# A change to a kernel

A Trainium2 kernel in raw Bass. Each change is traced through the code before it is run; then its result is given, and at the end why.

## The inputs

From the reference program:

~~~python
kernel_name = 'mk_gnn_preln_d1_gnn_r8_c4ee98'
_drawn_inputs = setup_inputs
def setup_inputs(seed: int=0):
    np.random.seed(seed)
    _w = jnp.asarray
    def _rec_inputs():
        import jax
        import jax.numpy as jnp
        _gk = jax.random.key(seed)
        x = -0.000202 + 1 * jax.random.normal(jax.random.fold_in(_gk, 1), (6250, 128), jnp.float32)
        src = jax.random.randint(jax.random.fold_in(_gk, 2), (200000,), 0, 6250, jnp.int32)
        dst = jnp.minimum((6250 * jax.random.uniform(jax.random.fold_in(_gk, 3), (200000,)) ** 2.0).astype(jnp.int32), 49999)
        _o = jnp.argsort(dst, stable=True)
        src = src[_o]
        dst = dst[_o]
        edge_attr_4 = -0.000107899 + 1.00008 * jax.random.normal(jax.random.fold_in(_gk, 11), (200000, 4), jnp.float32)
        edge_attr_8 = jax.random.uniform(jax.random.fold_in(_gk, 12), (200000, 8), jnp.float32, 0.0, 1)
        return (x, src, dst, edge_attr_4, edge_attr_8)
    x, src, dst, edge_attr_4, edge_attr_8 = _rec_inputs()
    def _L0_gnn_setup():
        import jax, jax.numpy as jnp
        import numpy as np
        MUL = 32
        N_NODES = 6250
        N_EDGES = 100000
        R3 = np.sqrt(3.0).astype(np.float32)
        key = jax.random.key(seed)
        ks = jax.random.split(key, 12)
        inp = {}
        inp['node_feats'] = jax.random.normal(ks[0], (N_NODES, 4 * MUL), dtype=jnp.float32)
        inp['edge_attrs'] = jax.random.normal(ks[1], (N_EDGES, 4), dtype=jnp.float32)
        inp['edge_feats'] = jax.random.uniform(ks[2], (N_EDGES, 8), dtype=jnp.float32)
        inp['edge_index'] = jax.random.randint(ks[3], (2, N_EDGES), 0, N_NODES)
        inp['W_up_s'] = jax.random.normal(ks[4], (MUL, MUL), dtype=jnp.float32)
        inp['W_up_v'] = jax.random.normal(ks[5], (MUL, MUL), dtype=jnp.float32)
        inp['A1'] = jax.random.normal(ks[6], (8, 64), dtype=jnp.float32) / np.sqrt(8.0)
        inp['b1'] = jnp.zeros((64,), dtype=jnp.float32)
        inp['A2'] = jax.random.normal(ks[7], (64, 64), dtype=jnp.float32) / np.sqrt(64.0)
        inp['b2'] = jnp.zeros((64,), dtype=jnp.float32)
        inp['A3'] = jax.random.normal(ks[8], (64, 4 * MUL), dtype=jnp.float32) * (10.0 * np.sqrt(6.0 / (64 + 4 * MUL)))
        inp['W_out_s'] = jax.random.normal(ks[9], (2 * MUL, MUL), dtype=jnp.float32)
        inp['W_out_v'] = jax.random.normal(ks[10], (2 * MUL, MUL), dtype=jnp.float32)
        return inp
    _L0_gnn_all = _L0_gnn_setup()
    _L0_gnn_in = {k: v for k, v in _L0_gnn_all.items() if k in ('W_up_s', 'W_up_v', 'A1', 'b1', 'A2', 'b2', 'A3', 'W_out_s', 'W_out_v')}
    del _L0_gnn_all
    return {'x': x, 'src': src, 'dst': dst, 'edge_attr_4': edge_attr_4, 'edge_attr_8': edge_attr_8, 'L0_gnn_W_up_s': _L0_gnn_in['W_up_s'], 'L0_gnn_W_up_v': _L0_gnn_in['W_up_v'], 'L0_gnn_A1': _L0_gnn_in['A1'], 'L0_gnn_b1': _L0_gnn_in['b1'], 'L0_gnn_A2': _L0_gnn_in['A2'], 'L0_gnn_b2': _L0_gnn_in['b2'], 'L0_gnn_A3': _L0_gnn_in['A3'], 'L0_gnn_W_out_s': _L0_gnn_in['W_out_s'], 'L0_gnn_W_out_v': _L0_gnn_in['W_out_v']}
def setup_inputs(seed=0):
    import zlib
    import numpy as np
    out = dict(_drawn_inputs(seed))
    spreads = {'L0_gnn_b1': (0.0, 0.1), 'L0_gnn_b2': (0.0, 0.1)}
    factors = {}
    for name, (base, spread) in spreads.items():
        noise = np.random.default_rng([zlib.crc32(name.encode()), seed]).standard_normal(out[name].shape)
        drawn = base * np.exp(spread * noise) if base else spread * noise
        out[name] = jnp.asarray(drawn.astype(out[name].dtype))
    for name, factor in factors.items():
        out[name] = (out[name] * factor).astype(out[name].dtype)
    return out
~~~

## The kernel

This version passes the check below. Parts that the changes do not touch are left out, as marked.

~~~python
from contextlib import ExitStack
import numpy as np
import concourse.bass as bass
from concourse import mybir
F32, I32 = mybir.dt.float32, mybir.dt.int32
ALU, ACT, AX = mybir.AluOpType, mybir.ActivationFunctionType, mybir.AxisListType
P = 128
MUL = 32
F = 4 * MUL
HID = 64
EF = 8
N_NODES, N_EDGES = 6250, 200000
NT = -(-N_NODES // P)
NPAD = NT * P
CT = 7
NCH = NT // CT
PIECES = [(0, 4), (4, 3)]
GROUP = 2 * P
QT = 4
QUADS = 4
OW = QT
TILES = QT * QUADS
BLOCK = TILES * P
BODY = 4
QB = BODY * QUADS
NB = -(-N_EDGES // (BLOCK * 2)) * 2
NJ = -(-NB // BODY)
NBP = NJ * BODY
LAST_QUADS = (NB - (NJ - 1) * BODY) * QUADS
LAST_OCTS = LAST_QUADS // 2
LAST_BLOCKS = LAST_QUADS // QUADS
RING = 2 * QUADS
HBUF = 2
NW = NB * BLOCK // GROUP
HT = TILES // 2
EPAD = NBP * BLOCK
W = 32
GP = 112
XW = NPAD + W
MAX_ROUNDS = NPAD // W + 1
PICK_SLOT = QT * RING - 1
SINGLE_SLOT = PICK_SLOT + 1
SINGLE_PART = P // BODY
PICKS = QB // RING
PICK_STEPS = 6
PICK_LAG = RING - PICK_STEPS
PICK_BLOCKS = [NT * c // PICK_STEPS for c in range(PICK_STEPS + 1)]
SLOTS = 2
MSG_SLOTS = 4
HOT_SLOTS = 4
OCTS = QB // 2
CH = 2 * F
OUT_LAG = 2
EPS = 1e-5
MLP_HALF = HT * P // 2
EF_ROWS = 48
MLP_WEIGHT_LOADS = 4
OCT_EDGES = 2 * QT * P
LAST_EDGES = N_EDGES - (NJ - 1) * BODY * BLOCK
MSG_CREDIT = RING
SCATTER_CREDIT = MSG_SLOTS
W_CREDIT = RING
SUMS_CREDIT = 2
TURN_CREDIT = 2
OUT_CREDIT = 2
ADD_CREDIT = 2 * OW
SRC_CREDIT = 16
PICKED_CREDIT = 1
PAIR_CREDIT = 1
def quad_tiles(p):
    o, half = divmod(p, 2)
    begins = [o * OCT_EDGES + w * GROUP + half * P for w in range(OW)]
    return sum(b < LAST_EDGES for b in begins)
def quad_gathers(p):
    if p == QB - 1:
        return QT - 2
    return QT - 1 if p % RING == RING - 1 else QT
def quad_slot(p):
    return QT * (p % RING) + (1 if p == QB - 1 else 0)
def gnn_layer_kernel(nc, x, xT, src, dst, dst_groups, picks, singles, attr, efT, W_up, A1, A2, A3, biases, W_out, outT):
    table = nc.dram_tensor("node_table", (NPAD, F), F32, kind="Internal").ap()
    starts_dram = nc.dram_tensor("window_starts", (1, NW), F32, kind="Internal").ap()
    spans_dram = nc.dram_tensor("window_spans", (1, NW), F32, kind="Internal").ap()
    ctx = ExitStack()
    with ctx:
        def sb(name, shape, dt=F32):
            return ctx.enter_context(nc.sbuf_tensor(name, shape, dt))
        def pb(name, shape):
            return ctx.enter_context(nc.psum_tensor(name, shape, F32))
        def sem(name):
            return ctx.enter_context(nc.semaphore(name))
        xT_sb = sb("xT_sb", [P, XW])
        center = sb("center", [P, P])
        w_up = sb("w_up", [F, F])
# ... lines 95 to 98 left out
        w_out = sb("w_out", [P, 2, F])
        identity = sb("identity", [P, P])
# ... lines 101 to 119 left out
        scaled_eps = sb("scaled_eps", [P, 1])
        std = sb("std", [P, NT])
        rstd = sb("rstd", [P, NT])
        rows = sb("rows", [P, SINGLE_SLOT + 1, F])
        msgs = sb("msgs", [P, MSG_SLOTS, QT, 2, F])
        onehot = sb("onehot", [P, HOT_SLOTS, HT, 4, W])
        rel = sb("rel", [P, HT])
        sums = sb("sums", [P, 2, CH + F])
# ... lines 128 to 136 left out
        src_in = sb("src_in", [P, BODY, TILES], I32)
        x_sb = sb("x_sb", [P, NT, F])
        tab_sb = sb("tab_sb", [P, NT, F])
        pick = x_sb
        relu_c = msgs[:].rearrange("p a b c d -> p (a b c d)")[:, 0:2 * CT * P].rearrange("p (b n) -> p b n", b=2)
        dst_g = h2[:].rearrange("p a b c -> p (a b c)")[0:GP, 0:NW // GP * GROUP].bitcast(I32).rearrange("p (g e) -> p g e", e=GROUP)
        ps_mlp = pb("ps_mlp", [P, 2, MLP_HALF])
        psw = pb("psw", [P, 2, 512])
        edge_w = psw[:].rearrange("p a b -> p (a b)")[:, QT * F // 2:QT * F // 2 + QT * F]
# ... lines 146 to 154 left out
        src_first = sem("src_first")
# ... lines 156 to 160 left out
        out_loaded = sem("out_loaded")
        center_built = sem("center_built")
        identity_built = sem("identity_built")
# ... lines 164 to 176 left out
        rounds_step = sem("rounds_step")
        edge_zeroed = sem("edge_zeroed")
        out_scaled = sem("out_scaled")
        round_step = sem("round_step")
        ef_loaded = [sem(f"ef_loaded{b}") for b in range(BODY)]
        attr_loaded = [sem(f"attr_loaded{b}") for b in range(BODY)]
        src_loaded = [sem(f"src_loaded{b}") for b in range(BODY)]
        gathered = [sem(f"gathered{p}") for p in range(QB)]
# ... lines 185 to 213 left out
        with nc.Block() as block:
            @block.sync
            def _(sp):
                for b in range(BODY):
                    sp.dma_start(src_in[:, b, :], src[b, :, :]).then_inc(src_first, 16)
                for c in range(NCH):
                    cols = slice(c * CT * P, (c + 1) * CT * P)
                    sp.dma_start(xT_sb[:, cols], xT[:, cols]).then_inc(xT_loaded[c], 16)
                    sp.dma_start(x_sb[:, c * CT:(c + 1) * CT, :],
                                 x[cols, :].rearrange("(t p) f -> p t f", p=P)).then_inc(x_loaded[c], 16)
                    if c == 1:
                        sp.dma_start(dst_g, dst_groups).then_inc(dst_loaded, 16)
                for c in range(NCH):
                    for k, (t0, nt) in enumerate(PIECES):
                        t = c * CT + t0
                        sp.wait_ge(table_piece[k], c + 1)
                        sp.dma_start(table[t * P:(t + nt) * P, :].rearrange("(t p) f -> p t f", p=P),
                                     tab_sb[:, t:t + nt, :]).then_inc(table_stored, 16)
                    if c == 1:
                        sp.wait_ge(groups_reduced, 3)
                        sp.dma_start(starts_dram.rearrange("a (p g) -> (a p) g", p=GP),
                                     group_stats[:, 0, :]).then_inc(groups_stored, 16)
                        sp.dma_start(spans_dram.rearrange("a (p g) -> (a p) g", p=GP),
                                     group_span[:, :]).then_inc(groups_stored, 16)
                sp.wait_ge(src_first, 16 * BODY)
            @block.gpsimd
            def _(pool):
                def variance(c):
                    pool.wait_ge(bn_done, c + 1)
                    n = slice(c * CT, (c + 1) * CT)
                    pool.tensor_tensor(mean_gap[:, n], bn[:, n, 1], bn[:, n, 4], ALU.subtract).then_inc(stats_step, 1)
                    pool.tensor_tensor(m2_sum[:, n], bn[:, n, 2], bn[:, n, 5], ALU.add).then_inc(stats_step, 1)
                    pool.wait_ge(stats_step, 5 * c + 1)
                    pool.tensor_tensor(gap_sq[:, n], mean_gap[:, n], mean_gap[:, n], ALU.mult).then_inc(stats_step, 1)
                    pool.wait_ge(stats_step, 5 * c + 3)
                    pool.tensor_scalar(gap_sq[:, n], gap_sq[:, n], F / 4.0, None, ALU.mult).then_inc(stats_step, 1)
                    pool.wait_ge(stats_step, 5 * c + 4)
                    pool.tensor_tensor(var_sum[:, n], gap_sq[:, n], m2_sum[:, n], ALU.add).then_inc(stats_step, 1)
                pool.memset(center[:, :], -1.0 / P).then_inc(center_built, 1)
                pool.wait_ge(center_built, 1)
                pool.affine_select(out=center[:, :], in_=center[:, :], compare_op=ALU.not_equal, fill=1.0 - 1.0 / P,
                                   base=0, pattern=[[-1, P]], channel_multiplier=1).then_inc(center_built, 1)
                pool.memset(identity[:, :], 0.0).then_inc(identity_built, 1)
                pool.wait_ge(identity_built, 1)
                pool.affine_select(out=identity[:, :], in_=identity[:, :], compare_op=ALU.not_equal, fill=1.0,
                                   base=0, pattern=[[-1, P]], channel_multiplier=1).then_inc(identity_built, 1)
                pool.iota(iota_i[:, :], pattern=[[1, W]], base=0, channel_multiplier=0).then_inc(iota_built, 1)
                pool.iota(node_i[:, :], pattern=[[P, NT]], base=0, channel_multiplier=1).then_inc(iota_built, 1)
                pool.memset(offset[:, :], 0.0).then_inc(iota_built, 1)
                pool.memset(scaled_eps[:, :], MUL * EPS).then_inc(iota_built, 1)
                pool.memset(xT_sb[:, NPAD:XW], 0.0).then_inc(edge_zeroed, 1)
                for c in range(NCH):
                    variance(c)
                pool.wait_ge(groups_stored, 32)
                pool.dma_start(span_row[:, :], spans_dram).then_inc(groups_back, 16)
                pool.dma_start(start_row[:, :], starts_dram).then_inc(groups_back, 16)
                pool.dma_start(start_all[:, :], starts_dram.broadcast_to([P, NW])).then_inc(groups_back, 16)
                pool.wait_ge(out_loaded, 16)
                pool.tensor_scalar(w_out[:, :, :], w_out[:, :, :], 0.1 * (2.0 * MUL) ** -0.5, None,
                                   ALU.mult).then_inc(out_scaled, 1)
                pool.wait_ge(out_scaled, 1)
                s3 = slice(3 * MUL, 4 * MUL)
                pool.tensor_scalar(w_out[s3, 1, 0:MUL], w_out[s3, 1, 0:MUL], 3.0 ** -0.5, None,
                                   ALU.mult).then_inc(out_scaled, 1)
                pool.wait_ge(out_scaled, 2)
                pool.wait_ge(identity_built, 2)
                pool.wait_ge(edge_zeroed, 1)
            @block.scalar
            def _(act):
                act.dma_start(w_up[:, :], W_up).then_inc(up_loaded, 16)
                act.dma_start(a1_bd[:, :], A1).then_inc(mlp_loaded, 16)
                act.dma_start(a2_bd[:, :], A2).then_inc(mlp_loaded, 16)
                act.dma_start(a3_bd[:, :], A3).then_inc(mlp_loaded, 16)
                act.dma_start(biases_sb[:, :], biases).then_inc(mlp_loaded, 16)
                act.dma_start(w_out[:, :, :], W_out).then_inc(out_loaded, 16)
                act.wait_ge(iota_built, 4)
                act.activation(warm[:, :], offset[:, :], ACT.Sqrt)
                def relu(c):
                    for k, (t0, nt) in enumerate(PIECES):
                        act.wait_ge(centered, 2 * c + k + 1)
                        if c >= 2:
                            act.wait_ge(up_done, 2 * (c - 2) + k + 1)
                        act.activation(relu_c[:, c % 2, t0 * P:(t0 + nt) * P], psc[:, k, 0:nt * P],
                                       ACT.Relu).then_inc(relu_done, 1)
                    n = slice(c * CT, (c + 1) * CT)
                    act.wait_ge(stats_step, 5 * (c + 1))
                    act.activation(std[:, n], var_sum[:, n], ACT.Sqrt, scale=MUL / F, bias=scaled_eps[:, 0:1]).then_inc(std_done, 1)
                def table_rows(c):
                    act.wait_ge(rstd_done, c + 1)
                    t0, nt = PIECES[0]
                    act.wait_ge(up_done, 2 * c + 1)
                    for t in range(c * CT + t0, c * CT + t0 + nt):
                        last = act.activation(tab_sb[:, t, :], psu[c % 2][:, 0, (t - c * CT) * P:(t - c * CT + 1) * P],
                                              ACT.Copy, scale=rstd[:, t:t + 1])
                    last.then_inc(table_piece[0], 1)
                relu(0)
                for c in range(NCH):
                    if c + 1 < NCH:
                        relu(c + 1)
                    table_rows(c)
            @block.vector
            def _(dve):
                def stats(c):
                    dve.wait_ge(x_loaded[c], 16)
                    for t in range(c * CT, (c + 1) * CT):
                        last = dve.bn_stats(bn[:, t, :], x_sb[:, t, :])
                    last.then_inc(bn_done, 1)
                def invert(c):
                    n = slice(c * CT, (c + 1) * CT)
                    dve.wait_ge(std_done, c + 1)
                    dve.reciprocal(rstd[:, n], std[:, n]).then_inc(rstd_done, 1)
                def table_rows(c):
                    t0, nt = PIECES[1]
                    n = slice(c * CT + t0, c * CT + t0 + nt)
                    dve.wait_ge(rstd_done, c + 1)
                    dve.wait_ge(up_done, 2 * c + 2)
                    dve.tensor_tensor(tab_sb[:, n, :], psu[c % 2][:, 1, 0:nt * P].rearrange("p (t f) -> p t f", f=F),
                                      rstd[:, n].unsqueeze(2).broadcast_to([P, nt, F]), ALU.mult).then_inc(table_piece[1], 1)
                def place_iota():
                    dve.wait_ge(iota_built, 4)
                    dve.wait_ge(up_done, 2 * NCH)
                    dve.tensor_copy(node_ps, node_i[:, :])
                    dve.tensor_copy(iota_ps, iota_i[:, :]).then_inc(rounds_step, 1)
                def count_rounds():
                    dve.wait_ge(groups_back, 48)
                    dve.tensor_reduce(span_max[:, :], span_row[:, :], AX.X, ALU.max).then_inc(rounds_step, 1)
                    dve.wait_ge(rounds_step, 2)
                    dve.tensor_copy(span_int[:, :], span_max[:, :]).then_inc(rounds_step, 1)
                    dve.wait_ge(rounds_step, 3)
                    dve.tensor_scalar(span_windows[:, :], span_int[:, :], W.bit_length() - 1, None,
                                      ALU.arith_shift_right).then_inc(rounds_step, 1)
                    dve.wait_ge(rounds_step, 4)
                    dve.tensor_scalar(rounds_sb[:, :], span_windows[:, :], 1.0, float(MAX_ROUNDS),
                                      ALU.add, ALU.min).then_inc(rounds_step, 1)
                    dve.wait_ge(rounds_step, 5)
                stats(0)
                stats(1)
                invert(0)
                dve.wait_ge(dst_loaded, 16)
                dve.tensor_reduce(group_stats[:, 0, :], dst_g, AX.X, ALU.min).then_inc(groups_reduced, 1)
                for c in range(NCH):
                    table_rows(c)
                    if c + 2 < NCH:
                        stats(c + 2)
                    if c + 1 < NCH:
                        invert(c + 1)
                    if c == 1:
                        dve.tensor_reduce(group_stats[:, 1, :], dst_g, AX.X, ALU.max).then_inc(groups_reduced, 1)
                        dve.wait_ge(groups_reduced, 2)
                        dve.tensor_tensor(group_span[:, :], group_stats[:, 1, :], group_stats[:, 0, :],
                                          ALU.subtract).then_inc(groups_reduced, 1)
                place_iota()
                count_rounds()
            @block.tensor
            def _(pe):
                pe.wait_ge(center_built, 2)
                def center_chunk(c):
                    pe.wait_ge(xT_loaded[c], 16)
                    for k, (t0, nt) in enumerate(PIECES):
                        if c >= 1:
                            pe.wait_ge(relu_done, 2 * (c - 1) + k + 1)
                        n0 = (c * CT + t0) * P
                        nc.tensor.matmul(psc[:, k, 0:nt * P], center[:, :], xT_sb[:, n0:n0 + nt * P],
                                         start=True, stop=True).then_inc(centered, 1)
                def up_chunk(c):
                    for k, (t0, nt) in enumerate(PIECES):
                        pe.wait_ge(relu_done, 2 * c + k + 1)
                        if c >= 2:
                            pe.wait_ge(table_piece[k], c - 1)
                        for t in range(nt):
                            last = nc.tensor.matmul(psu[c % 2][:, k, t * P:(t + 1) * P],
                                                    relu_c[:, c % 2, (t0 + t) * P:(t0 + t + 1) * P],
                                                    w_up[:, :], start=True, stop=True)
                        last.then_inc(up_done, 1)
                center_chunk(0)
                pe.wait_ge(up_loaded, 16)
                for c in range(NCH):
                    if c + 1 < NCH:
                        center_chunk(c + 1)
                    up_chunk(c)
                pe.wait_ge(mlp_loaded, 16 * MLP_WEIGHT_LOADS)
        rounds = nc.values_load(rounds_sb[0:1, 0:1], min_val=1, max_val=MAX_ROUNDS)
        with nc.Fori(0, rounds):
            with nc.Block() as block:
                @block.sync
                def _(sp):
# ... lines 400 to 411 left out
                    def claim_singles(j):
                        sp.wait_ge(list_loaded, j * 16 + 16)
                        sp.sem_inc(singles_claimed, 1)
                        sp.wait_ge(msgs_ready, j * QB + MSG_CREDIT)
                        sp.sem_inc(singles_claimed, 1)
                    def gather_singles(b):
# ... lines 418 to 421 left out
                        for e, node in enumerate(nodes, e0):
                            sp.dma_start(rows[e:e + 1, SINGLE_SLOT, :], table[bass.ds(node, 1), :]
                                         ).then_inc(singles_gathered[b], 16)
                    def load_block(j, b):
                        last_quad = b * QUADS + QUADS - 1
                        sp.wait_ge(gathered[last_quad], j * 16 * quad_gathers(last_quad) + 16 * quad_gathers(last_quad))
                        load_src(j + 1, b)
                        sp.wait_ge(l1_done, j * BODY + b + 1)
                        load_ef(j + 1, b)
                        sp.wait_ge(onehot_ready, j * OCTS + 2 * b + 2)
                        load_attr(j + 1, b)
# ... lines 433 to 435 left out
                    def load_picks(j, i):
                        sp.dma_start(picks_in[:, i, :], picks[bass.ds(j, 1), :].broadcast_to([P, P])).then_inc(picks_loaded, 16)
                    load_list(0)
                    load_picks(0, 0)
# ... lines 440 to 444 left out
                    sp.wait_ge(picks_loaded, 16)
                    load_picks(1, 1)
                    sp.wait_ge(table_stored, 16 * NCH * len(PIECES))
                    with sp.Fori(0, NJ - 1) as j:
                        claim_singles(j)
                        for b in range(BODY):
                            gather_singles(b)
                            if b == BODY - 1:
                                load_list(j + 1)
                            if b > 0:
                                load_block(j, b - 1)
                            if b % 2 == 1:
                                next_picks(j, b // 2)
                        load_block(j, BODY - 1)
                    sp.wait_ge(list_loaded, 16 * NJ)
                    sp.wait_ge(picks_loaded, 16 * NJ * PICKS)
                    for b in range(BODY):
                        sp.wait_ge(src_loaded[b], 16 * NJ)
                        sp.wait_ge(ef_loaded[b], 16 * NJ)
                        sp.wait_ge(attr_loaded[b], 32 * NJ)
                    for p in range(QB):
                        sp.wait_ge(gathered[p], (NJ - 1) * 16 * quad_gathers(p) + 16 * quad_tiles(p))
                    for b in range(BODY):
                        sp.dma_start(src_in[:, b, :], src[b, :, :]).then_inc(src_again, 16)
                    sp.wait_ge(src_again, 16 * BODY)
                @block.gpsimd
                def _(pool):
                    pool.wait_ge(table_stored, 16 * NCH * len(PIECES))
                    def gather(j, p, tiles=QT):
                        b, k = divmod(p, QUADS)
                        if k == 0:
                            pool.wait_ge(src_loaded[b], j * 16 + 16)
                        pool.wait_ge(msgs_ready, j * QB + p + 1)
                        pool.sem_inc(slots_claimed, 1)
                        for t in range(tiles):
                            at = QT * k + t
                            pool.indirect_dma_start(
                                out=rows[:, quad_slot(p) + t, :], out_offset=None, in_=table,
                                in_offset=bass.IndirectOffsetOnAxis(ap=src_in[:, b, at:at + 1], axis=0),
                            ).then_inc(gathered[p], 16)
                    with pool.Fori(0, NJ - 1) as j:
                        for p in range(QB):
                            gather(j, p, quad_gathers(p))
                    for p in range(LAST_QUADS):
                        gather(NJ - 1, p, quad_tiles(p))
                    for p in range(QB):
                        pool.wait_ge(gathered[p], (NJ - 1) * 16 * quad_gathers(p) + 16 * quad_tiles(p))
                    pool.dma_reset()
                @block.scalar
                def _(act):
                    act.sem_inc(h2_ready, PAIR_CREDIT)
                    act.sem_inc(sums_copied, SUMS_CREDIT)
                    act.sem_inc(turned_copied, TURN_CREDIT)
                    def silu_1(j, b):
                        act.wait_ge(l1_done, j * BODY + b + 1)
                        act.wait_ge(l2_done, j * BODY + b + PAIR_CREDIT)
                        act.activation(h1[:, :, :], ps_mlp[:, :, :], ACT.Silu, bias=biases_sb[:, 0:1]).then_inc(h1_ready, 1)
                    def silu_2(j, b):
                        act.wait_ge(l2_done, j * BODY + b + 1 + PAIR_CREDIT)
                        act.wait_ge(w_ready, j * QB + QUADS * b + QUADS)
                        act.activation(h2[:, b % HBUF, :, :], ps_mlp[:, :, :], ACT.Silu, bias=biases_sb[:, 1:2]).then_inc(h2_ready, 1)
                    def copy_sums(j, o, picks=True):
                        act.wait_ge(scatter_done, j * QB + 2 * o + 2 + SCATTER_CREDIT)
                        act.wait_ge(sums_turned, j * OCTS + o + 1)
                        k = o % (RING // 2)
                        cols = CH + F if picks and k < PICK_STEPS // 2 else CH
                        if cols > CH:
                            act.wait_ge(pick_used, (j * PICKS + o // (RING // 2)) * PICK_STEPS + 2 * k + 2)
                            act.wait_ge(picked, (j * PICKS + o // (RING // 2)) * 2 + (1 if k == 2 else 0) + PICKED_CREDIT)
                        act.activation(sums[:, o % 2, 0:cols], pss[:, o % 2, 0:cols], ACT.Copy).then_inc(sums_copied, 1)
                    def copy_turned(j, o):
                        act.wait_ge(sums_turned, j * OCTS + o + 1 + TURN_CREDIT)
                        act.wait_ge(out_ready, j * OCTS + o + 1)
                        act.activation(sums_t[:, o % 2], pst.rearrange("p (k n) -> p k n", k=2),
                                       ACT.Copy).then_inc(turned_copied, 1)
                    def iteration(j, first=False, last=False):
                        for o in range(LAST_OCTS if last else OCTS):
                            b, h = divmod(o, 2)
                            ahead = (j, b + 1) if b + 1 < BODY else (j + 1, 0)
                            before = not (first and o == 0)
                            if before:
                                copy_sums(j, o - 1, not last)
                            if not (last and b + 1 >= LAST_BLOCKS):
                                (silu_1 if h == 0 else silu_2)(*ahead)
                            if before:
                                copy_turned(j, o - 1)
                    silu_1(0, 0)
                    silu_2(0, 0)
                    iteration(0, first=True)
                    with act.Fori(1, NJ - 1) as j:
                        iteration(j)
                    iteration(NJ - 1, last=True)
                    copy_sums(NJ - 1, LAST_OCTS - 1, False)
                    copy_turned(NJ - 1, LAST_OCTS - 1)
                @block.vector
                def _(dve):
# ... lines 541 to 580 left out
                    def place_picked(j, i, n):
                        dve.wait_ge(sums_copied, j * OCTS + i * RING // 2 + 2 + n + SUMS_CREDIT)
                        dve.wait_ge(picked, (j * PICKS + i) * 2 + n + PICKED_CREDIT)
                        so_far = rows[:, PICK_SLOT, :] if n else sums[:, 1, CH:CH + F]
                        dve.tensor_tensor(rows[:, PICK_SLOT, :], so_far, sums[:, 0, CH:CH + F],
                                          ALU.add).then_inc(picked, 1)
                        if n:
                            dve.wait_ge(picked, (j * PICKS + i) * 2 + 2 + PICKED_CREDIT)
                    def messages(j, p, tiles, singles):
                        dve.wait_ge(gathered[p], j * 16 * quad_gathers(p) + 16 * tiles)
                        if singles:
                            for b in range(BODY):
                                dve.wait_ge(singles_gathered[b], j * 16 * SINGLE_PART + 16 * SINGLE_PART)
                        dve.wait_ge(w_ready, j * QB + p + 1 + W_CREDIT)
                        dve.wait_ge(scatter_done, j * QB + p + 1)
                        g = rows[:, quad_slot(p):quad_slot(p) + QT, :].rearrange("p t (c u) -> p t c u", c=4)
                        m = msgs[:, p % MSG_SLOTS].rearrange("p t k (c u) -> p t k c u", c=4)
                        w = edge_w.rearrange("p (t k c u) -> p t k c u", t=QT, k=2, c=2)
                        dve.tensor_tensor(m[:, :, :, 0, :], g[:, :, 0, :].unsqueeze(2).broadcast_to([P, QT, 2, MUL]),
                                          w[:, :, :, 0, :], ALU.mult)
                        dve.tensor_tensor(m[:, :, :, 1:4, :],
                                          g[:, :, 1:4, :].unsqueeze(2).broadcast_to([P, QT, 2, 3, MUL]),
                                          w[:, :, :, 1, :].unsqueeze(3).broadcast_to([P, QT, 2, 3, MUL]),
                                          ALU.mult).then_inc(msgs_ready, 1)
                    def load_starts(j, o):
                        return nc.values_load_multi_w_load_instructions(
# ... lines 607 to 615 left out
                    def iteration(j, first=False, last=False):
                        for p in range(LAST_QUADS if last else QB):
                            g = p // 2 + 1
                            half, r = divmod(p, RING)
                            ahead = (j + g // OCTS, g % OCTS) if not (last and 2 * g >= LAST_QUADS) else None
                            o = p // 2 - OUT_LAG
                            if p % 2 == 0 and not (first and o < 0):
                                starts = load_starts(j, o)
                                for i in range(OW):
                                    add_window(j, o, i, starts[i])
                            if not last and r in (RING - 3, RING - 1):
                                place_picked(j, half, (r - RING + 3) // 2)
                            messages(j, p, quad_tiles(p) if last else quad_gathers(p), not last and p == QB - 1)
                            if not last and r >= PICK_LAG:
                                dve.wait_ge(pick_used, (j * PICKS + half) * PICK_STEPS + r - PICK_LAG + 1)
                                pick_blocks(j * PICKS + half + 1, (half + 1) % 2, r - PICK_LAG)
                            if ahead and p % 2 == 0:
                                relative(*ahead)
                                equal(*ahead)
                            elif ahead:
                                scale(*ahead)
# ... lines 637 to 730 left out
                    def iteration(j, first=False, last=False):
                        for p in range(LAST_QUADS if last else QB):
                            o, half = divmod(p, 2)
                            b, q = divmod(p, QUADS)
                            ahead = (j, b + 1) if b + 1 < BODY else (j + 1, 0)
                            if half == 1 and not (first and o == 0):
                                project(j, o - 1)
                            if half == 0 and not (last and b + 1 >= LAST_BLOCKS):
                                (layer_1 if q == 0 else layer_2)(*ahead)
                            if p + 1 < (LAST_QUADS if last else QB):
                                layer_3(j, p + 1)
                            elif not last:
                                layer_3(j + 1, 0)
                            scatter(j, p)
                            if half == 0 and not (first and o == 0):
                                turn(j, o - 1)
                            if not last and p % RING < PICK_STEPS:
                                pick_rows(j, p)
# ... lines 749 to 762 left out
            def _(sp):
                sp.dma_start(outT, xT_sb[:, 0:NPAD]).then_inc(out_stored, 16)
                sp.wait_ge(out_stored, 16)
FEATURES = np.concatenate([np.arange(MUL)] + [MUL + 3 * np.arange(MUL) + i for i in range(3)])
WEIGHT_COLUMNS = np.concatenate([MUL * k + np.arange(MUL) for k in (0, 2, 1, 3)])
# ... lines 768 to 772 left out
def kernel(x, src, dst, edge_attr_4, edge_attr_8, L0_gnn_W_up_s, L0_gnn_W_up_v, L0_gnn_A1, L0_gnn_b1, L0_gnn_A2,
# ... lines 774 to 779 left out
    x_pad = np.pad(x, ((0, NPAD - N_NODES), (0, 0)))
    dst_pad = np.pad(dst, (0, pad), mode="edge")
    octs = lambda a: a.reshape(NBP, OCTS // BODY, OW, 2, P, -1).transpose(0, 1, 3, 2, 4, 5)
    tiles = lambda a: np.ascontiguousarray(octs(a).reshape(NBP, TILES, P, -1).transpose(0, 2, 1, 3).reshape(NBP, P, -1))
# ... lines 784 to 787 left out
    a1, a2, a3 = np.asarray(L0_gnn_A1), np.asarray(L0_gnn_A2), np.asarray(L0_gnn_A3)[:, WEIGHT_COLUMNS]
    out_s, out_v = np.asarray(L0_gnn_W_out_s), np.asarray(L0_gnn_W_out_v)
    arrays = {
        "x": x_pad,
        "xT": np.ascontiguousarray(x_pad[:, FEATURES].T),
        "src": senders,
        "picks": picks,
# ... lines 795 to 805 left out
        "biases": np.ascontiguousarray(np.tile(np.stack([np.asarray(L0_gnn_b1), np.asarray(L0_gnn_b2)], axis=1), (2, 1))),
# ... lines 807 to 811 left out
    args = {n: nc.dram_tensor(f"in_{n}", a.shape, mybir.dt.from_np(a.dtype), kind="ExternalInput").ap()
            for n, a in arrays.items()}
    outT = nc.dram_tensor("out_T", (F, NPAD), F32, kind="ExternalOutput").ap()
# ... lines 815 to 821 left out
~~~

## The check

Each version is built for the chip and then run in the instruction-level simulator with its race detector on. The run must end, and the outputs must be finite and agree with the reference within bounds. A version can fail by a data race, a semaphore race, a deadlock, NaN or inf, wrong values, a read of memory that it has not written, or a refusal by the build. The simulator fills memory that was never written with NaN and refuses most reads of bytes that still belong to an earlier tile.

## Change 1, to the kernel above

~~~diff
--- before.py
+++ after.py
@@ -57,6 +57,11 @@
 MLP_WEIGHT_LOADS = 4
 OCT_EDGES = 2 * QT * P
 LAST_EDGES = N_EDGES - (NJ - 1) * BODY * BLOCK
+RAW_QUADS = 4
+RAW_TILES = RAW_QUADS * QT
+RAW_BATCHES = RAW_QUADS // 2
+RB = 2 * QT
+RAW_BETWEEN = (3, 3, 3, 2, 2, 2, 1)
 MSG_CREDIT = RING
 SCATTER_CREDIT = MSG_SLOTS
 W_CREDIT = RING
@@ -121,6 +126,15 @@
         std = sb("std", [P, NT])
         rstd = sb("rstd", [P, NT])
         rows = sb("rows", [P, SINGLE_SLOT + 1, F])
+        first_rows = sb("first_rows", [P, RAW_TILES, F])
+        raw_bn = sb("raw_bn", [P, RAW_TILES, 6])
+        raw_mean = sb("raw_mean", [P, RAW_TILES])
+        raw_gap = sb("raw_gap", [P, RAW_TILES])
+        raw_sq = sb("raw_sq", [P, RAW_TILES])
+        raw_m2 = sb("raw_m2", [P, RAW_TILES])
+        raw_var = sb("raw_var", [P, RAW_TILES])
+        raw_std = sb("raw_std", [P, RAW_TILES])
+        raw_rstd = sb("raw_rstd", [P, RAW_TILES])
         msgs = sb("msgs", [P, MSG_SLOTS, QT, 2, F])
         onehot = sb("onehot", [P, HOT_SLOTS, HT, 4, W])
         rel = sb("rel", [P, HT])
@@ -139,6 +153,7 @@
         tab_sb = sb("tab_sb", [P, NT, F])
         pick = x_sb
         relu_c = msgs[:].rearrange("p a b c d -> p (a b c d)")[:, 0:2 * CT * P].rearrange("p (b n) -> p b n", b=2)
+        raw_t = msgs[:].rearrange("p a b c d -> p (a b c d)")[:, 2 * CT * P:2 * CT * P + RB * P].rearrange("p (h n) -> p h n", h=2)
         dst_g = h2[:].rearrange("p a b c -> p (a b c)")[0:GP, 0:NW // GP * GROUP].bitcast(I32).rearrange("p (g e) -> p g e", e=GROUP)
         ps_mlp = pb("ps_mlp", [P, 2, MLP_HALF])
         psw = pb("psw", [P, 2, 512])
@@ -177,6 +192,17 @@
         rounds_step = sem("rounds_step")
         edge_zeroed = sem("edge_zeroed")
         out_scaled = sem("out_scaled")
+        raw_gathered = [sem(f"raw_gathered{q}") for q in range(RAW_QUADS)]
+        raw_step = sem("raw_step")
+        raw_stats = sem("raw_stats")
+        raw_std_done = sem("raw_std_done")
+        raw_inverted = sem("raw_inverted")
+        raw_relu_done = sem("raw_relu_done")
+        raw_turned = sem("raw_turned")
+        raw_copied_act = sem("raw_copied_act")
+        raw_copied_dve = sem("raw_copied_dve")
+        raw_up_done = sem("raw_up_done")
+        raw_scaled = sem("raw_scaled")
         round_step = sem("round_step")
         ef_loaded = [sem(f"ef_loaded{b}") for b in range(BODY)]
         attr_loaded = [sem(f"attr_loaded{b}") for b in range(BODY)]
@@ -262,7 +288,18 @@
                 pool.memset(offset[:, :], 0.0).then_inc(iota_built, 1)
                 pool.memset(scaled_eps[:, :], MUL * EPS).then_inc(iota_built, 1)
                 pool.memset(xT_sb[:, NPAD:XW], 0.0).then_inc(edge_zeroed, 1)
+                def gather_raw(t):
+                    q, i = divmod(t, QT)
+                    b, k = divmod(q, QUADS)
+                    at = QT * k + i
+                    pool.indirect_dma_start(
+                        out=first_rows[:, t, :], out_offset=None, in_=x,
+                        in_offset=bass.IndirectOffsetOnAxis(ap=src_in[:, b, at:at + 1], axis=0),
+                    ).then_inc(raw_gathered[q], 16)
+                pool.wait_ge(src_first, 16 * BODY)
                 for c in range(NCH):
+                    for t in range(sum(RAW_BETWEEN[:c]), sum(RAW_BETWEEN[:c + 1])):
+                        gather_raw(t)
                     variance(c)
                 pool.wait_ge(groups_stored, 32)
                 pool.dma_start(span_row[:, :], spans_dram).then_inc(groups_back, 16)
@@ -306,11 +343,30 @@
                         last = act.activation(tab_sb[:, t, :], psu[c % 2][:, 0, (t - c * CT) * P:(t - c * CT + 1) * P],
                                               ACT.Copy, scale=rstd[:, t:t + 1])
                     last.then_inc(table_piece[0], 1)
+                def raw_relu(k):
+                    n = slice(k * RB, (k + 1) * RB)
+                    act.wait_ge(raw_stats, k + 1)
+                    act.activation(raw_std[:, n], raw_var[:, n], ACT.Sqrt, scale=MUL / F,
+                                   bias=scaled_eps[:, 0:1]).then_inc(raw_std_done, 1)
+                    for t in range(k * RB, (k + 1) * RB):
+                        last = act.activation(first_rows[:, t, :], first_rows[:, t, :], ACT.Relu, bias=raw_mean[:, t:t + 1])
+                    last.then_inc(raw_relu_done, 1)
+                def raw_copy(k):
+                    act.wait_ge(raw_turned, k + 1)
+                    if k >= 1:
+                        act.wait_ge(raw_up_done, k)
+                    act.activation(raw_t[:, 0, :], ps_mlp[:, 0, :], ACT.Copy).then_inc(raw_copied_act, 1)
                 relu(0)
                 for c in range(NCH):
                     if c + 1 < NCH:
                         relu(c + 1)
                     table_rows(c)
+                    if c == NCH - 2:
+                        raw_relu(0)
+                for k in range(RAW_BATCHES):
+                    if k + 1 < RAW_BATCHES:
+                        raw_relu(k + 1)
+                    raw_copy(k)
             @block.vector
             def _(dve):
                 def stats(c):
@@ -346,6 +402,41 @@
                     dve.tensor_scalar(rounds_sb[:, :], span_windows[:, :], 1.0, float(MAX_ROUNDS),
                                       ALU.add, ALU.min).then_inc(rounds_step, 1)
                     dve.wait_ge(rounds_step, 5)
+                def raw_statistics(k):
+                    for q in range(2 * k, 2 * k + 2):
+                        dve.wait_ge(raw_gathered[q], 16 * QT)
+                    n = slice(k * RB, (k + 1) * RB)
+                    for t in range(k * RB, (k + 1) * RB):
+                        last = dve.bn_stats(raw_bn[:, t, :], first_rows[:, t, :])
+                    last.then_inc(raw_step, 1)
+                    dve.wait_ge(raw_step, 7 * k + 1)
+                    dve.tensor_tensor(raw_gap[:, n], raw_bn[:, n, 1], raw_bn[:, n, 4], ALU.subtract).then_inc(raw_step, 1)
+                    dve.tensor_tensor(raw_m2[:, n], raw_bn[:, n, 2], raw_bn[:, n, 5], ALU.add).then_inc(raw_step, 1)
+                    dve.tensor_tensor(raw_mean[:, n], raw_bn[:, n, 1], raw_bn[:, n, 4], ALU.add).then_inc(raw_step, 1)
+                    dve.wait_ge(raw_step, 7 * k + 4)
+                    dve.tensor_tensor(raw_sq[:, n], raw_gap[:, n], raw_gap[:, n], ALU.mult).then_inc(raw_step, 1)
+                    dve.wait_ge(raw_step, 7 * k + 5)
+                    dve.tensor_scalar(raw_sq[:, n], raw_sq[:, n], F / 4.0, None, ALU.mult).then_inc(raw_step, 1)
+                    dve.wait_ge(raw_step, 7 * k + 6)
+                    dve.tensor_tensor(raw_var[:, n], raw_sq[:, n], raw_m2[:, n], ALU.add).then_inc(raw_step, 1)
+                    dve.tensor_scalar(raw_mean[:, n], raw_mean[:, n], -0.5, None, ALU.mult).then_inc(raw_stats, 1)
+                    dve.wait_ge(raw_step, 7 * k + 7)
+                def raw_copy(k):
+                    dve.wait_ge(raw_turned, k + 1)
+                    if k >= 1:
+                        dve.wait_ge(raw_up_done, k)
+                    dve.tensor_copy(raw_t[:, 1, :], ps_mlp[:, 1, :]).then_inc(raw_copied_dve, 1)
+                def raw_scale(k):
+                    n = slice(k * RB, (k + 1) * RB)
+                    dve.wait_ge(raw_std_done, k + 1)
+                    dve.reciprocal(raw_rstd[:, n], raw_std[:, n]).then_inc(raw_inverted, 1)
+                    dve.wait_ge(raw_up_done, k + 1)
+                    dve.wait_ge(raw_inverted, k + 1)
+                    for h in range(2):
+                        n = slice(k * RB + h * QT, k * RB + (h + 1) * QT)
+                        dve.tensor_tensor(first_rows[:, n, :], psw[:, h, :].rearrange("p (t f) -> p t f", f=F),
+                                          raw_rstd[:, n].unsqueeze(2).broadcast_to([P, QT, F]),
+                                          ALU.mult).then_inc(raw_scaled, 1)
                 stats(0)
                 stats(1)
                 invert(0)
@@ -362,8 +453,18 @@
                         dve.wait_ge(groups_reduced, 2)
                         dve.tensor_tensor(group_span[:, :], group_stats[:, 1, :], group_stats[:, 0, :],
                                           ALU.subtract).then_inc(groups_reduced, 1)
+                    if c in (NCH - 4, NCH - 2):
+                        raw_statistics((c - NCH + 4) // 2)
                 place_iota()
+                for k in range(RAW_BATCHES):
+                    raw_copy(k)
+                    if k + 2 < RAW_BATCHES:
+                        raw_statistics(k + 2)
+                    if k >= 1:
+                        raw_scale(k - 1)
                 count_rounds()
+                raw_scale(RAW_BATCHES - 1)
+                dve.wait_ge(raw_scaled, 2 * RAW_BATCHES)
             @block.tensor
             def _(pe):
                 pe.wait_ge(center_built, 2)
@@ -391,6 +492,31 @@
                     if c + 1 < NCH:
                         center_chunk(c + 1)
                     up_chunk(c)
+                def raw_turn(k):
+                    pe.wait_ge(raw_relu_done, k + 1)
+                    if k >= 1:
+                        pe.wait_ge(raw_copied_act, k)
+                        pe.wait_ge(raw_copied_dve, k)
+                    for i in range(RB):
+                        last = nc.tensor.transpose(ps_mlp[:, i // QT, (i % QT) * P:(i % QT + 1) * P],
+                                                   first_rows[:, k * RB + i, :], identity[:, :])
+                    last.then_inc(raw_turned, 1)
+                def raw_up(k):
+                    pe.wait_ge(raw_copied_act, k + 1)
+                    pe.wait_ge(raw_copied_dve, k + 1)
+                    if k >= 1:
+                        pe.wait_ge(raw_scaled, 2 * k)
+                    for i in range(RB):
+                        last = nc.tensor.matmul(psw[:, i // QT, (i % QT) * P:(i % QT + 1) * P],
+                                                raw_t[:, i // QT, (i % QT) * P:(i % QT + 1) * P],
+                                                w_up[:, :], start=True, stop=True)
+                    last.then_inc(raw_up_done, 1)
+                pe.wait_ge(identity_built, 2)
+                raw_turn(0)
+                for k in range(RAW_BATCHES):
+                    if k + 1 < RAW_BATCHES:
+                        raw_turn(k + 1)
+                    raw_up(k)
                 pe.wait_ge(mlp_loaded, 16 * MLP_WEIGHT_LOADS)
         rounds = nc.values_load(rounds_sb[0:1, 0:1], min_val=1, max_val=MAX_ROUNDS)
         with nc.Fori(0, rounds):
@@ -482,7 +608,11 @@
                                 out=rows[:, quad_slot(p) + t, :], out_offset=None, in_=table,
                                 in_offset=bass.IndirectOffsetOnAxis(ap=src_in[:, b, at:at + 1], axis=0),
                             ).then_inc(gathered[p], 16)
-                    with pool.Fori(0, NJ - 1) as j:
+                    for p in range(RAW_QUADS):
+                        pool.sem_inc(gathered[p], 16 * QT)
+                    for p in range(RAW_QUADS, QB):
+                        gather(0, p, quad_gathers(p))
+                    with pool.Fori(1, NJ - 1) as j:
                         for p in range(QB):
                             gather(j, p, quad_gathers(p))
                     for p in range(LAST_QUADS):
@@ -586,14 +716,15 @@
                                           ALU.add).then_inc(picked, 1)
                         if n:
                             dve.wait_ge(picked, (j * PICKS + i) * 2 + 2 + PICKED_CREDIT)
-                    def messages(j, p, tiles, singles):
+                    def messages(j, p, tiles, singles, first):
                         dve.wait_ge(gathered[p], j * 16 * quad_gathers(p) + 16 * tiles)
                         if singles:
                             for b in range(BODY):
                                 dve.wait_ge(singles_gathered[b], j * 16 * SINGLE_PART + 16 * SINGLE_PART)
                         dve.wait_ge(w_ready, j * QB + p + 1 + W_CREDIT)
                         dve.wait_ge(scatter_done, j * QB + p + 1)
-                        g = rows[:, quad_slot(p):quad_slot(p) + QT, :].rearrange("p t (c u) -> p t c u", c=4)
+                        held = first_rows[:, QT * p:QT * p + QT, :] if first else rows[:, quad_slot(p):quad_slot(p) + QT, :]
+                        g = held.rearrange("p t (c u) -> p t c u", c=4)
                         m = msgs[:, p % MSG_SLOTS].rearrange("p t k (c u) -> p t k c u", c=4)
                         w = edge_w.rearrange("p (t k c u) -> p t k c u", t=QT, k=2, c=2)
                         dve.tensor_tensor(m[:, :, :, 0, :], g[:, :, 0, :].unsqueeze(2).broadcast_to([P, QT, 2, MUL]),
@@ -625,7 +756,8 @@
                                     add_window(j, o, i, starts[i])
                             if not last and r in (RING - 3, RING - 1):
                                 place_picked(j, half, (r - RING + 3) // 2)
-                            messages(j, p, quad_tiles(p) if last else quad_gathers(p), not last and p == QB - 1)
+                            messages(j, p, quad_tiles(p) if last else quad_gathers(p), not last and p == QB - 1,
+                                     first and p < RAW_QUADS)
                             if not last and r >= PICK_LAG:
                                 dve.wait_ge(pick_used, (j * PICKS + half) * PICK_STEPS + r - PICK_LAG + 1)
                                 pick_blocks(j * PICKS + half + 1, (half + 1) % 2, r - PICK_LAG)
@@ -788,7 +920,7 @@
     a1, a2, a3 = np.asarray(L0_gnn_A1), np.asarray(L0_gnn_A2), np.asarray(L0_gnn_A3)[:, WEIGHT_COLUMNS]
     out_s, out_v = np.asarray(L0_gnn_W_out_s), np.asarray(L0_gnn_W_out_v)
     arrays = {
-        "x": x_pad,
+        "x": np.ascontiguousarray(x_pad[:, FEATURES]),
         "xT": np.ascontiguousarray(x_pad[:, FEATURES].T),
         "src": senders,
         "picks": picks,
~~~

### Trace

1. Hunks in order.
 - Constants: RAW_QUADS=4, RAW_TILES=16, RAW_BATCHES=2, RB=8, and RAW_BETWEEN with running sums 3, 6, 9, 11, 13, 15, 16.
 - SBUF: `first_rows` and eight small `raw_*` buffers. `raw_t` is a view of `msgs`.
 - Semaphores: four `raw_gathered` and ten others.
 - Pool prologue: 16 indirect gathers of `x` by `src_in`.
 - ACT, DVE and PE prologues: statistics, relu, transpose into `ps_mlp`, product into `psw`, scale.
 - Main loop, Pool: quads 0..3 of j=0 become `sem_inc(gathered[p], 64)`.
 - Main loop, DVE: `messages` reads `first_rows` for those quads.
 - Host: `x` columns are permuted by FEATURES.

2. Shapes and space. `first_rows` takes 16*128*4 = 8192 B per partition and the small buffers 384 + 7*64 = 832 B. The old total cannot be formed because many allocations are left out. `raw_t` starts at column 1792 and ends at 2816, inside the 4*4*2*128 = 4096 columns of `msgs`. `relu_c` ends at 1792, so the two views are disjoint.

3. Are the gathered indices the right ones and already loaded? `pool.wait_ge(src_first, 16 * BODY)` requires 64, the sum of all four loads. Tile t has q=t//4, b=0, at=4q+i, the same column as `gather(0, q)`. `quad_gathers(0..3)` is 4 and `quad_tiles` is not involved at j=0. Each `raw_gathered[q]` receives 4*16 = 64 and its wait asks for 64, the full count that the Trainium skill's DMA page requires for landed data.

4. Can the interleaving starve? `raw_statistics(0)` runs at c=3 and needs tiles 0..7. They are issued before Pool's `variance(2)`, tiles 6 and 7 behind `variance(1)`, which follows `bn_done` 2, reached by `stats(1)` at the start. `raw_statistics(1)` runs at c=5 and needs tile 15, issued after `variance(5)`; that needs `bn_done` 6 from `stats(5)` at c=3. ACT's `relu(6)` precedes `raw_relu(0)`, so `std_done` 7 and DVE's `invert(6)` do not depend on the new work. No cycle appears here.

5. Statistics on DVE. For k=0 `raw_step` runs: bn 1; gap, m2, mean 2..4; square 5; scale 6; variance 7. Waits 1, 4, 5 and 6 match each reader; 7 stands behind the last instruction. For k=1 the base is 7, giving 8, 11, 12, 13, 14. The final `raw_mean` scaling raises `raw_stats` after the variance instruction in the strict FIFO. ACT then reads `raw_var` and `raw_mean` behind `raw_stats`. The in-place relu on `first_rows` also comes after the bn reads.

6. Arithmetic. The mean is (m1+m4)/2, and -0.5 gives its negative as bias, so relu(x-mean). The deviation is sqrt(MUL/F*var_sum + MUL*EPS), the same expression as the table. A column permutation leaves the total mean and variance unchanged, though the partial halves differ. `xT` also uses FEATURES, so rows of `w_up` meet the same feature order. A transpose gives [feature, edge], the layout of `relu_c`, and the matmul gives [edge, F]. All operands are fp32, and each output is 128 columns within one bank.

7. Transpose and copy handshakes, run by hand.
 - PE: turn(0) after relu 1; turn(1) after relu 2 and both copies 1; up(0) after copies 1; up(1) after copies 2 and `raw_scaled` 2.
 - ACT: relu(1), copy(0) after turned 1, copy(1) after turned 2 and `raw_up_done` 1.
 - DVE: copy(0), copy(1), scale(0), `count_rounds`, scale(1).
 - scale(0) needs up 1, and raises `raw_scaled` to 2, releasing up(1). scale(1) raises it to 4, and the last DVE wait is 4. The chain ends.

8. Hazards inside that chain. `raw_t` is rewritten only after `raw_up_done` 1. `ps_mlp` is rewritten by turn(1) after both copies. ACT reads bank h=0 while DVE reads h=1, separate banks. `psw` is rewritten after both scales. `first_rows[0:8]` is overwritten by scale(0) after up 1, hence after the transposes that read it. Identity is guarded by `identity_built` 2 and `w_up` by the earlier `up_loaded` wait.

9. Do `psc`, `psu`, `node_ps` or `iota_ps` overlap `ps_mlp` or `psw`? Their definitions are left out. Two `psu` pairs and `psc` occupy six of eight banks, so some sharing is forced. If `psc` is the shared pair, `raw_relu_done` 1 follows all ACT relus and up(6) on PE has waited for them, which orders the reuse. If `psu` shared, `table_rows(6)` would be exposed to turn(0). If the two constants were in `psw`, up(0) would overwrite them after `place_iota`. The printed lines settle neither; this remains the chief uncertainty.

10. The main loop's skipped gathers. Pool adds 64 to `gathered[0..3]`; `messages(0,p)` asks for 64. `load_block(0,0)` waits for `gathered[3]` 64 and then rewrites `src_in[:,0]`; its prologue readers finished before DVE passed the `raw_gathered` waits. At j=1, `gather(1,0)` needs `src_loaded[0]` 32 and `msgs_ready` 17; with credit 8 that is nine messages, beyond `messages(0,0)`. Could a later DMA satisfy the first wait? For p=3, SP's wait precedes the `load_src` on which `gather(1,0)` depends. For p=0..2 the message count orders it. The totals at the end remain (NJ-1)*64 plus the last share.

11. Slots and later rounds. At j=0, quads 8..11 still write `rows` slots 0..15 before their readers, and partial last quads read slots written earlier. `first_rows` is not written in the loop, so each round rereads the same finished values. `slots_claimed` is raised four fewer times; no printed wait uses it, and `add_window`, `load_src`, `layer_3` and the others are left out in whole or part. `first` is passed as `first and p < RAW_QUADS`, so p=4 returns to `rows`.

12. Weighing. No printed line yields a fault on any schedule. The riskiest new access is turn(0) writing `ps_mlp` while the table rows finish; it is closed by `pe.wait_ge(raw_relu_done, k + 1)` provided the hidden sharing is with `psc`. The new handling of `gathered` is closed by the `msgs_ready` wait in `gather`. The forecast is a pass, with PSUM aliasing as the main remaining doubt.

Verdict before the run: it passes the check (chance of passing: 76 in 100).

### Result

The version failed with a data race.

~~~text
RaceCondition: Serialization hazard (Pool instruction with Q7 core 6 reading SBUF partitions 96-111 then Pool instruction with Q7 core 0 reading SBUF partitions 96-111): the earlier instruction completes at semaphore $140 >= 64 and engine Pool has only waited for $140 >= 0 when the current instruction issues; two Q7 cores both reading, or both writing, the same 16 SBUF partitions at the same time can corrupt data and hang the Pool engine (seen on trn2 hardware). Make the Pool engine wait for the earlier instruction's completion before it issues the current one.
Earlier instruction:
I-192 :  PL DMACopy out=[dt.float32@first_rows_set+1408:[[2048, 128], [1, 128]]] in=[dt.float32@in_x_set:[[128, 6272], [1, 128]], dt.int32@src_in_set+11:[[64, 128], [1, 1]], R[Pool_last_index_190]] queue=qPoolDynamic mode=Copy oob_is_err=True cce_op=AluOpType.bypass single_packet=False ant_dge_precooked=False  update:S[raw_gathered2]+=16
Current instruction:
I-239 :  PL TensorScalarPtr wait:S[out_scaled]>=1 out=[dt.float32@w_out_set+24704:[[256, 32], [1, 32]]] in=[dt.float32@w_out_set+24704:[[256, 32], [1, 32]], 0.5773502691896257] op0=AluOpType.mult reverse0=False op1=AluOpType.bypass reverse1=False apply_transpose=False is_tensor_scalar_addr=False is_scalar_tensor_tensor=False is_tensor_tensor_scan=False negate_second_output=False  update:S[out_scaled]++1
~~~

## Trying a fix

The earlier instruction, I-192, writes `first_rows` at 1408 = 11*128 from index column 11: `gather_raw(11)`, the fourth gather on `raw_gathered[2]`, complete at 64 ($140). Its indices lie on all partitions, so core 6 reads 96-111. I-239 is the scaling of `w_out[s3, 1, 0:MUL]`, whose operand starts at partition 96, so core 0 reads 96-111. Pool waits for `out_scaled` 1 there, but never for `raw_gathered`; DVE's wait for `raw_gathered[2]` does not hold Pool. The change set this off by issuing gathers before that instruction in `gather_raw`. The other three quads have the same gap. Pool must wait for 64 on all four semaphores before the `s3` scaling. Waiting just there leaves the interleaving intact; the other printed Pool compute instructions start at partition 0, where cores keep their own partitions.

~~~diff
--- before.py
+++ after.py
@@ -310,4 +310,6 @@
                                    ALU.mult).then_inc(out_scaled, 1)
                 pool.wait_ge(out_scaled, 1)
+                for q in range(RAW_QUADS):
+                    pool.wait_ge(raw_gathered[q], 16 * QT)
                 s3 = slice(3 * MUL, 4 * MUL)
                 pool.tensor_scalar(w_out[s3, 1, 0:MUL], w_out[s3, 1, 0:MUL], 3.0 ** -0.5, None,
~~~

Each semaphore gets four increments of 16, so 64 proves that all its gathers finished before core 0 reads 96-111. All sixteen are issued before `variance(6)`, and none depends on the scaling behind the new waits, so no cycle arises. No space or count changes. The remaining risk is a fault hidden by this one: PSUM aliases in left-out lines, or an unprinted wait on `slots_claimed`. The printed handshakes look complete, which favours a pass. Chance of passing: 83 in 100.

The patched version stopped with an error in the simulator.

~~~text
RuntimeError: Attempt to update semaphore #165 gathered0 in software dma but it must start at 0 and instead its value is 64
~~~

### A second try, on top of the first

The first fault is gone: the run no longer stops at the Q7 overlap, and another fault of the change shows. Semaphore #165, `gathered0`, held 64 when a software DMA was to update it. The Pool loop `pool.sem_inc(gathered[p], 16 * QT)` puts 64 there for p = 0..3; their first gathers come at j=1 and find it nonzero. The Trainium skill's DMA page likewise demands 0 at the first DMA use. The repair must drop those increments and lower every printed count on these four semaphores by 64: in `load_block`, `messages` and both final loops. At j=0 `load_block` then waits for 0, and the change also skipped Pool's wait for `src_loaded[0]` 16. SP therefore takes that wait before overwriting `src_in`. `messages` needs no `gathered` wait when it reads `first_rows`.

~~~diff
--- before.py
+++ after.py
@@ -81,4 +81,6 @@
         return QT - 2
     return QT - 1 if p % RING == RING - 1 else QT
+def gathered_count(j, p, tiles):
+    return j * 16 * quad_gathers(p) + 16 * (tiles - (QT if p < RAW_QUADS else 0))
 def quad_slot(p):
     return QT * (p % RING) + (1 if p == QB - 1 else 0)
@@ -553,5 +555,6 @@
                     def load_block(j, b):
                         last_quad = b * QUADS + QUADS - 1
-                        sp.wait_ge(gathered[last_quad], j * 16 * quad_gathers(last_quad) + 16 * quad_gathers(last_quad))
+                        sp.wait_ge(gathered[last_quad], gathered_count(j, last_quad, quad_gathers(last_quad)))
+                        sp.wait_ge(src_loaded[b], j * 16 + 16)
                         load_src(j + 1, b)
                         sp.wait_ge(l1_done, j * BODY + b + 1)
@@ -592,5 +595,5 @@
                         sp.wait_ge(attr_loaded[b], 32 * NJ)
                     for p in range(QB):
-                        sp.wait_ge(gathered[p], (NJ - 1) * 16 * quad_gathers(p) + 16 * quad_tiles(p))
+                        sp.wait_ge(gathered[p], gathered_count(NJ - 1, p, quad_tiles(p)))
                     for b in range(BODY):
                         sp.dma_start(src_in[:, b, :], src[b, :, :]).then_inc(src_again, 16)
@@ -611,6 +614,4 @@
                                 in_offset=bass.IndirectOffsetOnAxis(ap=src_in[:, b, at:at + 1], axis=0),
                             ).then_inc(gathered[p], 16)
-                    for p in range(RAW_QUADS):
-                        pool.sem_inc(gathered[p], 16 * QT)
                     for p in range(RAW_QUADS, QB):
                         gather(0, p, quad_gathers(p))
@@ -621,5 +622,5 @@
                         gather(NJ - 1, p, quad_tiles(p))
                     for p in range(QB):
-                        pool.wait_ge(gathered[p], (NJ - 1) * 16 * quad_gathers(p) + 16 * quad_tiles(p))
+                        pool.wait_ge(gathered[p], gathered_count(NJ - 1, p, quad_tiles(p)))
                     pool.dma_reset()
                 @block.scalar
@@ -720,5 +721,6 @@
                             dve.wait_ge(picked, (j * PICKS + i) * 2 + 2 + PICKED_CREDIT)
                     def messages(j, p, tiles, singles, first):
-                        dve.wait_ge(gathered[p], j * 16 * quad_gathers(p) + 16 * tiles)
+                        if not first:
+                            dve.wait_ge(gathered[p], gathered_count(j, p, tiles))
                         if singles:
                             for b in range(BODY):
~~~

The four semaphores now start at 0 and reach 64*j after the gathers of iteration j, which matches every lowered wait; the others keep their counts. Before `load_src(j + 1, b)`, `src_loaded[b]` is due to have 16*(j+1), so the added wait should not block. The remaining risks are a left-out line that still counts `gathered` or `slots_claimed` the old way, and the PSUM aliases, since the main loop has not yet been seen to run to its end. Chance of passing: 78 in 100.

The patched version passed the check.

The pass confirms both repairs together in the simulator; the patched version was not run on a chip. It cures both faults and keeps the early gathers. "The other three quads have the same gap" is false, as is "must wait for 64 on all four": `variance(6)` already awaits quads 0 and 1. The second try's "At j=0 `load_block` then waits for 0" holds for block 0 alone; the counts for blocks 1 to 3 are unchanged. The `src_loaded` wait repeats existing order for blocks 1 to 3, and for block 0 from j=1 on. Its need for block 0 at j=0 rests on left-out lines, which first raise `src_loaded[0]`.

## Why change 1 failed

Two rules decide the case.

Quads 0 and 1 had an indirect order: `raw_statistics(0)` precedes `stats(6)`, which `variance(6)` awaits. `raw_statistics(1)`, which awaits quads 2 and 3, follows `stats(6)`, so only those two lacked one. Before the change no prologue gather read indices from SBUF on Pool, and the full `w_out` scaling was awaited.

The second rule is that a semaphore which a software DMA updates must start at 0 at its first DMA use. Before the change `gather(0, p)` was the first update of `gathered[0..3]`. So a `sem_inc` must not stand in for the missing count before the semaphore's first such DMA.

The hazard between cores is real on trn2. Whether this pair collides there was not run: the intervening full-`w_out` instruction may, by per-core FIFO, already follow core 6's index read.

The trace in hindsight. No step visited the tail of Pool's prologue, the `w_out` scalings behind the new gathers. Step 3 checked Pool's `src_first` wait and DVE's `raw_gathered` waits, never whether Pool itself is held until its gathers finish. Step 4 took the interleaving only as a question of starvation, and its claim that `std_done` 7 and `invert(6)` do not depend on the new work is false: `relu(6)` waits for `stats_step` 35 from `variance(6)`, which awaits `stats(6)`, which DVE runs after `raw_statistics(0)`. No cycle follows from it, since tiles 0..7 are issued long before.

Step 10 came to the second fault's line and checked the sums of `gathered[0..3]` and whether a later DMA could satisfy the first wait. It did not ask whether a software DMA may start on a semaphore that an engine has already raised. Step 12 repeats this in calling the new handling closed, and its "No printed line yields a fault on any schedule" is false.

The printed code showed both: `s3 = slice(3 * MUL, 4 * MUL)` starts at partition 96 while the gathers' index operand starts at 0, and `pool.sem_inc(gathered[p], 16 * QT)` stands before the first gather on those semaphores.

Step 9's PSUM doubt is not a fault found: the patched version leaves the uses of `ps_mlp` and `psw` in place, and its run reported no fault. That settles only the simulator.

To carry over. When indirect DMAs are added to the Pool queue, list the later Pool compute instructions whose operand shares partitions with the index operand but starts at another one, and check that Pool waits, directly or through another engine, for the gathers' full count first. When gathers are removed from a software DMA's semaphore, lower the waits instead of raising the semaphore by hand before its first DMA.
